# A change to a kernel

A Trainium2 kernel in raw Bass. Each change is traced through the code before it is run; then its result is given, and at the end why.

## The inputs

From the reference program:

~~~python
kernel_name = 'mk_xattn_seq_d4_seqx_r8_14e508'
~~~

The reference program's inputs, by name, type and shape:

~~~text
x: float32 [32, 64, 256]
ctx_2048: float32 [32, 64, 256]
mask_BxS2_bf1: bool [32, 64]
mask_BxS2_ik0: int32 [32, 64]
mask_1x1xSxS2_fc1: float32 [1, 1, 64, 64]
mask_Bx1xSxS2_ff1: float32 [32, 1, 64, 64]
L0_xattn_gamma: float32 [64]
L0_xattn_beta: float32 [64]
L0_xattn_Wq: float32 [512, 64]
L0_xattn_bq: float32 [512]
L0_xattn_Wkv: float32 [1024, 64]
L0_xattn_bkv: float32 [1024]
L0_xattn_Wo: float32 [64, 512]
L0_xattn_bo: float32 [64]
L1_xattn_Wq: float32 [256, 256]
L1_xattn_Wk: float32 [256, 256]
L1_xattn_Wv: float32 [256, 256]
L1_xattn_Wo: float32 [256, 256]
L1_xattn_ln_gamma: float32 [256]
L1_xattn_ln_beta: float32 [256]
L1_xattn_gate: float32 [1]
L2_xattn_q_w: float32 [256, 256]
L2_xattn_q_b: float32 [256]
L2_xattn_kv_w: float32 [256, 512]
L2_xattn_kv_b: float32 [512]
L2_xattn_out_w: float32 [256, 256]
L2_xattn_out_b: float32 [256]
L2_xattn_postnorm_w: float32 [256]
L2_xattn_mlp_w1: float32 [256, 1024]
L2_xattn_mlp_b1: float32 [1024]
L2_xattn_mlp_w2: float32 [1024, 256]
L2_xattn_mlp_b2: float32 [256]
L3_xattn_ln1_s: float32 [256]
L3_xattn_ln1_b: float32 [256]
L3_xattn_w_qkv: float32 [256, 768]
L3_xattn_b_qkv: float32 [768]
L3_xattn_w_ao: float32 [256, 256]
L3_xattn_b_ao: float32 [256]
L3_xattn_ln2_s: float32 [256]
L3_xattn_ln2_b: float32 [256]
L3_xattn_w_q: float32 [256, 256]
L3_xattn_b_q: float32 [256]
L3_xattn_w_kv: float32 [256, 512]
L3_xattn_b_kv: float32 [512]
L3_xattn_w_co: float32 [256, 256]
L3_xattn_b_co: float32 [256]
L3_xattn_ln3_s: float32 [256]
L3_xattn_ln3_b: float32 [256]
L3_xattn_w1: float32 [256, 1024]
L3_xattn_b1: float32 [1024]
L3_xattn_w2: float32 [1024, 256]
L3_xattn_b2: float32 [256]
~~~

## The kernel

This version passes the check below. Parts that the changes do not touch are left out, as marked.

~~~python
from contextlib import ExitStack
import numpy as np
import concourse.bass as bass
from concourse import mybir
F32 = mybir.dt.float32
F32R = mybir.dt.float32r
U8 = mybir.dt.uint8
I32 = mybir.dt.int32
ALU = mybir.AluOpType
ACT = mybir.ActivationFunctionType
AX = mybir.AxisListType
P = 128
NSEQ, S, D = 32, 64, 256
PAIRS = NSEQ // 2
KT = D // P
H0 = 8
HEADS, HD = 16, 16
HB = HEADS // KT
HID = 4 * D
MT = HID // P
NEG = -1.0e30
COLS = {}
# ... lines 23 to 28 left out
NCOLS = sum(n for _, n in COLS.values())
ROWS = ["l2_bo", "l2_b2", "l3_bao", "l3_bco", "l3_b2"]
WB = {"q0": (KT, D), "k0": (KT, D), "v0": (KT, D), "o0": (KT, D),
      "q1": (KT, D), "k1": (KT, D), "v1": (KT, D), "o1": (KT, D), "w1": (KT, HID), "w2": (MT, D)}
WC = dict(WB)
WCOLS = sum(a * b for a, b in WB.values())
def attention_fills(a, blocks):
    return ([(a, "s", f, c) for f in range(KT) for c in range(blocks)]
            + [x for f in range(KT) for x in [(a, "t", f, c) for c in range(blocks)] + [(a, "o", f)]]
            + [(a, "p")])
FILLS_B = (["xT", "nT0"] + [(0, "q"), (0, "k", 0), (0, "v", 0)] + attention_fills(0, 1) + ["x2T"]
           + [(1, "q"), (1, "k", 0), (1, "k", 1), (1, "v", 0), (1, "v", 1)] + attention_fills(1, 2)
           + ["nT1", "h0", "h1", "y"])
# ... lines 42 to 47 stand in the diff
    ctx = ExitStack()
    with ctx:
        sb = lambda name, shape, dt=F32: ctx.enter_context(nc.sbuf_tensor(name, shape, dt))
        bank = lambda name: ctx.enter_context(nc.psum_tensor(name, [P, 512], F32))
        sems = []
        def sem(name):
            sems.append(ctx.enter_context(nc.semaphore(name)))
            return sems[-1]
# ... lines 56 to 59 left out
        cols = sb("cols", [P, NCOLS])
        col = lambda name: cols[:, COLS[name][0]:COLS[name][0] + COLS[name][1]]
        gate = sb("gate", [P, 1])
        tanh_gate = sb("tanh_gate", [P, 1])
        bv_raw = sb("bv_raw", [S, H0])
# ... lines 65 to 68 left out
        out_bias0 = sb("out_bias0", [P, 1])
        wb = sb("wb", [P, WCOLS])
        wc = sb("wc", [P, WCOLS])
        def weights(tile, table):
            got, at = {}, 0
# ... lines 74 to 77 left out
        WBt, WCt = weights(wb, WB), weights(wc, WC)
        fold = sb("fold", [P, 20])
        FOLD = {"bk1": (0, KT), "bv1": (2, KT), "q3": (4, KT), "k3": (6, KT), "v3": (8, KT), "q4": (10, KT), "b1": (12, MT)}
        fcol = lambda name: fold[:, FOLD[name][0]:FOLD[name][0] + FOLD[name][1]]
# ... lines 82 to 107 stand in the diff
        rec_a = sb("rec_a", [P, 2, KT])
        x1 = sb("x1", [P, D])
        scores_bank = [bank("scores0"), bank("scores1")]
        transposed_bank = bank("transposed")
# ... lines 112 to 118 stand in the diff
            T = Stage()
            T.banks, T.fills, T.W = banks, {f: n for n, f in enumerate(fills)}, W
            t = lambda n, shape, dt=F32: sb(f"{name}_{n}", shape, dt)
            T.c = t("c", [P, D])
            T.stats, T.mv, T.eps, T.msq, T.rstd = t("stats", [P, 6]), t("mv", [P, 2]), t("eps", [P, 1]), t("msq", [P, 1]), t("rstd", [P, 1])
# ... lines 124 to 143 left out
        B = stage("b", [bank("b_bank0")], FILLS_B, 2, WBt)
        B.x2T = sb("b_x2T", [P, KT, P])
        C = stage("c", [bank("c_bank0"), bank("c_bank1")], FILLS_C, 1, WCt)
        def views(scratch, table):
            got, at = [], 0
# ... lines 149 to 152 left out
        rows, wq_raw, wk_raw, wo_raw = views(B.kblk[:, :, :, :, :, :].rearrange("p f c b h k -> p (f c b h k)"),
                                             ((P, len(ROWS), D), (P, H0, P), (P, H0, P), (S, H0, S)))
        wv_raw, spread = views(B.p[:, :, :].rearrange("p f k -> p (f k)"), ((S, H0, P), (P, 4 * KT, P)))
        spread = spread.rearrange("p (n k) q -> p n k q", k=KT)
# ... lines 157 to 162 left out
        m4_raw = sb("m4_raw", [P, S])
        m4_mul = sb("m4_mul", [P, S])
# ... lines 165 to 171 stand in the diff
            n = T.fills[name]
            i, k = n % len(T.banks), n // len(T.banks)
            if k:
                eng.wait_ge(T.free[i], k)
            return T.banks[i]
        def filled(T, ins, name):
            ins.then_inc(T.full[T.fills[name] % len(T.banks)], 1)
# ... lines 179 to 184 left out
        def bc(ap, axis, n):
            ap = ap.unsqueeze(axis)
            shape = list(ap.shape)
            shape[axis] = n
            return ap.to_broadcast(shape)
        mm = nc.tensor.matmul
        def load_a(sp, i):
# ... lines 192 to 211 stand in the diff
                sp.wait_ge(loaded, n)
                sp.sem_inc(setup["raw"], 1)
            @block.gpsimd
            def _(pool):
                pool.memset(ident[:, :], 0.0).then_inc(setup["zeros"], 1)
                pool.memset(head_mask[:, :], 1.0).then_inc(setup["zeros"], 1)
                pool.memset(mean_of_all[:, :], 1.0 / P).then_inc(setup["consts"], 1)
                pool.memset(minus_half[:, :], -0.5).then_inc(setup["consts"], 1)
                pool.memset(B.v[:, :, :, :, :, :], 0.0).then_inc(setup["consts"], 1)
                pool.memset(C.v[:, :, :, :, :, :], 0.0).then_inc(setup["consts"], 1)
                pool.wait_ge(setup["zeros"], 2)
                pool.affine_select(out=ident[:, :], in_=ident[:, :], compare_op=ALU.not_equal, fill=1.0,
                                   base=0, pattern=[[-1, P]], channel_multiplier=1).then_inc(setup["consts"], 1)
                pool.affine_select(out=head_mask[:, :], in_=head_mask[:, :], compare_op=ALU.is_ge, fill=0.0,
                                   base=0, pattern=[[-HD, HB]], channel_multiplier=1).then_inc(setup["zeros"], 1)
                pool.wait_ge(setup["zeros"], 3)
                pool.affine_select(out=head_mask[:, :], in_=head_mask[:, :], compare_op=ALU.is_ge, fill=0.0,
                                   base=HD - 1, pattern=[[HD, HB]], channel_multiplier=-1).then_inc(setup["consts"], 1)
            @block.tensor
            def _(pe):
                pe.wait_ge(setup["raw"], 1)
                for h in range(H0):
                    last = mm(scores_bank[0][:, h * S:(h + 1) * S], wv_raw[:, h, :], wo_raw[:, h, :], start=True, stop=True)
                last.then_inc(setup["mid_ps"], 1)
                for h in range(H0):
                    for half in range(2):
# ... lines 238 to 265 stand in the diff
                for n, (split, raw) in enumerate(((wq_split, wq_raw), (wk_split, wk_raw))):
                    dve.tensor_copy(split[:, :, :], raw[:, :, :]).then_inc(setup["step"], 1)
                    dve.wait_ge(setup["step"], n + 1)
                    dve.tensor_tensor(split[S:P, :, :], raw[S:P, :, :], split[S:P, :, :].bitcast(F32), ALU.subtract)
                dve.wait_ge(setup["mid_ps"], 2)
                dve.tensor_copy(wvo_hi[:, :], scores_bank[0][:, :]).then_inc(setup["step"], 1)
# ... lines 272 to 307 stand in the diff
                sp.dma_start(m1_raw[b * S:(b + 1) * S, :], dram["mask1"][bass.ds(2 * i + b, 1), :].rearrange("o k -> (o k)").partition_broadcast(S)).then_inc(loaded, 16)
                sp.dma_start(m2_raw[b * S:(b + 1) * S, :], dram["mask2"][bass.ds(2 * i + b, 1), :].rearrange("o k -> (o k)").partition_broadcast(S)).then_inc(loaded, 16)
            return 5 * 16
        def load_c(sp, i):
            sp.dma_start(C.c[:, :], dram["ctx"][pair(i)].rearrange("n c s -> (n c) s")).then_inc(loaded, 16)
            sp.dma_start(m4_raw[:, :], dram["mask4"][pair(i)].rearrange("n q k -> (n q) k")).then_inc(loaded, 16)
            return 2 * 16
        nc.all_engine_barrier(sems_to_clear=clear)
        def head_step(h, k=0.0):
            return 8 + 4.75 * h + k
        def pe_a():
            yield 1
            pe = nc.tensor
            pe.wait_ge(A["mv"], 2)
            mm(project_bank[:, 0:2], mean_of_all[:, :], mv_a[:, :, 0], start=True, stop=True).then_inc(A["mean_ps"], 1)
            yield 3
            pe.wait_ge(A["var"], 1)
            mm(project_bank[:, 2:4], mean_of_all[:, :], small_a[:, 3, :], start=True, stop=True).then_inc(A["var_ps"], 1)
            yield 6
            pe.wait_ge(A["csplit"], 1)
# ... lines 328 to 340 stand in the diff
                mm(project_bank[:, :], wq_split[:, h, :], x_hi[:, :, :], start=True, stop=False)
                mm(project_bank[:, :], wq_split[:, h, :], x_lo[:, :, :], start=False, stop=True).then_inc(A["q_ps"], 1)
            def project_keys(h):
                pe.wait_ge(A["q_lo"], h + 1)
                mm(project_bank[:, :], wk_split[:, h, :], c_hi[:, :, :], start=True, stop=False)
                mm(project_bank[:, :], wk_split[:, h, :], c_lo[:, :, :], start=False, stop=True).then_inc(A["k_ps"], 1)
            def score(h, n):
                pe.wait_ge(A["k_lo"], h + 1)
# ... lines 349 to 358 stand in the diff
                if n:
                    pe.wait_ge(A["pt0"], h + 1)
                elif h:
                    pe.wait_ge(A["pt1"], h)
                for qt in range(KT):
# ... lines 364 to 367 left out
            def attend(h):
                pe.wait_ge(A["pt0"], h + 1)
                pe.wait_ge(A["pt1"], h + 1)
                for kt in range(KT):
                    for n in range(2):
                        last = mm(attended_bank[n * S:(n + 1) * S, 0:D], v_a[:, n, kt, h * S:(h + 1) * S], pt_a[:, n, kt, :],
                                  start=h == 0 and kt == 0, stop=h == H0 - 1 and kt == KT - 1)
                last.then_inc(A["att"], 1)
            yield head_step(0)
            project(0)
            yield head_step(0, 0.5)
# ... lines 379 to 399 stand in the diff
            dve = nc.vector
            yield 0
            for n in range(2):
                dve.bn_stats(stats_a[:, n, :], x_dup[:, n, :]).then_inc(A["stats"], 1)
            dve.wait_ge(A["stats"], 2)
            for n in range(2):
                dve.bn_aggr(mv_a[:, n, :], stats_a[:, n, :]).then_inc(A["mv"], 1)
            yield 2
            mean, dev, sq, var, eps, scale, shift, bias = (small_a[:, j, :] for j in range(8))
            dve.wait_ge(A["mean_ps"], 1)
            dve.tensor_copy(mean, project_bank[:, 0:2]).then_inc(A["mean"], 1)
            dve.wait_ge(A["mean"], 1)
            dve.tensor_tensor(dev, mv_a[:, :, 0], mean, ALU.subtract).then_inc(A["dev"], 1)
            dve.wait_ge(A["dev"], 1)
            dve.tensor_tensor(sq, dev, dev, ALU.mult).then_inc(A["sq"], 1)
            dve.wait_ge(A["sq"], 1)
            dve.tensor_tensor(var, sq, mv_a[:, :, 1], ALU.add).then_inc(A["var"], 1)
            yield 4
            dve.wait_ge(A["chi"], 1)
# ... lines 419 to 424 stand in the diff
            dve.wait_ge(A["rstd"], 1)
            dve.tensor_scalar(scale, bias, col("l0_gamma"), None, ALU.mult).then_inc(A["scale"], 1)
            dve.wait_ge(A["scale"], 1)
            dve.tensor_tensor(shift, mean, scale, ALU.mult).then_inc(A["shift"], 1)
            dve.wait_ge(A["shift"], 1)
            dve.tensor_scalar(bias, shift, -1.0, col("l0_beta"), ALU.mult, ALU.add).then_inc(A["bias"], 1)
            dve.wait_ge(A["bias"], 1)
            for n in range(2):
# ... lines 433 to 449 stand in the diff
                dve.wait_ge(A["max"], 2 * h + n + 1)
                if h:
                    dve.wait_ge(A["exp"], 2 * h - 1 + n)
                dve.tensor_scalar(nmax_a[:, n, :], max_a[:, n, :], -(S ** -0.5), None, ALU.mult).then_inc(A["nmax"], 1)
            yield head_step(0, 0.25)
            low_queries(0)
            yield head_step(0, 0.75)
# ... lines 457 to 482 stand in the diff
            if b_runs:
                dve.wait_ge(B.full[0], 1)
                dve.wait_ge(B.s["res"], 1)
            dve.tensor_tensor(x1[:, :], attended_bank[:, 0:D], res_a[:, :], ALU.add).then_inc(A["x1"], 1)
        def act_a():
            act = nc.scalar
            yield 0
# ... lines 490 to 511 stand in the diff
                if h:
                    act.wait_ge(A["trans"], 2 * h - 1 + n)
                    act.wait_ge(A["rec"], 2 * h - 1 + n)
                for qt in range(KT):
                    last = act.activation(p_a[:, n, qt, :], scores_bank[n][:, qt * D:(qt + 1) * D], ACT.Exp, scale=S ** -0.5,
                                          bias=nmax_a[:, n, qt:qt + 1], accum_out=sum_a[:, n, qt:qt + 1])
                last.then_inc(A["exp"], 1)
            yield head_step(0, 0.25)
# ... lines 520 to 547 stand in the diff
            for h in range(H0):
                for n in range(2):
                    yield head_step(h, 2.25)
                    pool.wait_ge(A["rec"], 2 * h + n + 1)
                    for qt in range(KT):
                        last = pool.tensor_scalar(p_a[:, n, qt, :], p_a[:, n, qt, :], rec_a[:, n, qt:qt + 1], 1.0, ALU.mult, ALU.mult)
                    last.then_inc(A["prob"], 1)
# ... lines 555 to 558 left out
        B.blocks, C.blocks = (1, 2), (1, 1)
# ... lines 560 to 585 left out
        def pe_attention(T, a, base):
            pe, blocks = nc.tensor, T.blocks[a]
# ... lines 588 to 623 left out
        def dve_attention(T, a, base, masked):
            dve, blocks = nc.vector, T.blocks[a]
# ... lines 626 to 631 left out
            for f in range(KT):
                i = 2 * a + f + 1
                for c in range(blocks):
                    yield base + 1.5 + f + 0.5 * c
                    ps = wait_fill(T, dve, (a, "s", f, c))
                    ins = masked(c, ps[:, :].rearrange("p (h k) -> p h k", h=HB), view(f)[:, c, :, :])
# ... lines 638 to 675 left out
        def pool_keys(T, a, c, base, f):
            pool, blocks = nc.gpsimd, T.blocks[a]
# ... lines 678 to 684 left out
        def pool_attention(T, a, base, mask_add):
            pool, blocks = nc.gpsimd, T.blocks[a]
# ... lines 687 to 703 left out
            nc.gpsimd.tensor_tensor(T.res[:, :], src, row_bias[:, row, :], ALU.add).then_inc(T.s["res"], 1)
        def dve_norm(T, n, step, src, eps, rms=False):
# ... lines 706 to 711 left out
            mean, var = T.mv[:, 0:1], T.mv[:, 1:2]
            if rms:
                dve.scalar_tensor_tensor(T.msq[:, :], mean, mean, var, ALU.mult, ALU.add).then_inc(T.s["msq"], 1)
                dve.wait_ge(T.s["msq"], 1)
                var = T.msq[:, :]
            dve.tensor_scalar(T.eps[:, :], var, eps, None, ALU.add).then_inc(T.s["eps"], 1)
# ... lines 718 to 728 left out
            nc.gpsimd.tensor_tensor(T.rstd[:, :], T.eps[:, :], minus_half[:, 0:1], ALU.pow).then_inc(T.s["rstd"], 1)
# ... lines 730 to 746 left out
        def dve_bias(T, step, name, dst, bias):
# ... lines 748 to 750 left out
            ins = nc.vector.tensor_tensor(dst, ps[:, 0:n * P].rearrange("p (m t) -> p m t", t=P), bc(bias, 2, P), ALU.add)
            release(T, ins, name)
        def pe_mlp(T, n, step):
            pe = nc.tensor
            for half in range(2):
                yield step + 1.5 * half
                written(T, pe, f"nT{n}")
                ps = fill_bank(T, pe, f"h{half}")
                for m in range(MT // 2):
                    cols_ = slice((half * MT // 2 + m) * P, (half * MT // 2 + m + 1) * P)
# ... lines 761 to 771 stand in the diff
            for half in range(2):
                m = half * MT // 2
                yield from dve_bias(T, step + 0.7 + 1.5 * half, f"h{half}", T.hid[:, m:m + MT // 2, :], bias[:, m:m + MT // 2])
            yield step + 6
            ps = wait_fill(T, nc.vector, "y")
            nc.vector.wait_ge(T.s["res"], 3)
# ... lines 778 to 785 left out
        def pe_b():
# ... lines 787 to 815 left out
        def dve_b(c_runs):
# ... lines 817 to 841 left out
        def act_b():
            yield from act_copy(B, 1, "xT", B.xT[:, :, :], 2 * D)
            yield from act_norm(B, 0, 0)
            yield from act_copy(B, 3.8, (0, "q"), B.qT[:, :, :], D)
            yield from act_values(B, 0, 0, 4.8)
            yield from act_attention(B, 0, 5)
            yield from act_copy(B, 16.5, "x2T", B.x2T[:, :, :], D)
            for c in range(2):
                yield from act_values(B, 1, c, 18.8 + 0.5 * c)
            yield from act_attention(B, 1, 19)
            yield from act_norm(B, 1, 30)
            yield from act_mlp(B, 34)
        def pool_b():
            yield from pool_residual(B, 0, 0, x1[:, :], 0, lambda pool: None)
            yield from pool_norm(B, 0, 0)
            yield from pool_attention(B, 0, 5, None)
            yield from pool_residual(B, 1, 16.5, B.mid[:, 0, :], 1, lambda pool: written(B, pool, (0, "p")))
            yield from pool_attention(B, 1, 19, None)
            yield from pool_norm(B, 1, 30)
            yield from pool_residual(B, 2, 31.5, B.mid[:, 0, :], 2, lambda pool: written(B, pool, (1, "p")))
        def pe_c():
            pe = nc.tensor
            yield 0
            pe_transposes(C, "xT", [C.c])
            yield from pe_norm(C, 0, 0)
            yield 3.5
            written(C, pe, "nT0")
            pe_project_T(C, (0, "q"), C.W["q0"], C.xnT)
            yield 4
            pe_project_T(C, (0, "k", 0), C.W["k0"], C.xnT)
            yield 4.5
            pe_values(C, (0, "v", 0), C.W["v0"], C.xnT)
            yield from pe_attention(C, 0, 5)
            yield from pe_norm(C, 1, 16)
            yield 19.5
            written(C, pe, "nT1")
            pe_project_T(C, (1, "q"), C.W["q1"], C.xnT)
            yield 20
            written(C, pe, "xT")
            pe_project_T(C, (1, "k", 0), C.W["k1"], C.xT)
            yield 20.5
            pe_values(C, (1, "v", 0), C.W["v1"], C.xT)
            yield from pe_attention(C, 1, 21)
            yield from pe_norm(C, 2, 32)
            yield from pe_mlp(C, 2, 36)
        def dve_c():
# ... lines 888 to 906 left out
        def act_c():
            yield from act_copy(C, 1, "xT", C.xT[:, 0:KT, :], D)
            yield from act_norm(C, 0, 0)
            yield from act_values(C, 0, 0, 4.8)
            yield from act_attention(C, 0, 5)
            yield from act_norm(C, 1, 16)
            yield from act_values(C, 1, 0, 20.8)
            yield from act_attention(C, 1, 21)
            yield from act_norm(C, 2, 32)
            yield from act_mlp(C, 36)
        def pool_c():
            yield from pool_residual(C, 0, 0, x3[:, :], 3, lambda pool: None)
            yield from pool_norm(C, 0, 0)
            yield from pool_attention(C, 0, 5, self_add)
            yield from pool_residual(C, 1, 16.5, C.mid[:, 0, :], 4, lambda pool: written(C, pool, (0, "p")))
            yield from pool_norm(C, 1, 16)
            yield 20
            nc.gpsimd.wait_ge(C.s["mask"], 2)
# ... lines 925 to 947 stand in the diff
                        sp.sem_inc(stored, 16)
                    if b and a:
                        sp.wait_ge(B.full[0], 1)
                        sp.wait_ge(B.s["xn"], 1)
                        sp.wait_ge(B.s["mask"], 2)
                    if a:
                        n += load_b(sp, i)
                    if c and b:
                        sp.wait_ge(C.full[0], 1)
                        sp.wait_ge(C.s["mask"], 2)
                    if b:
                        n += load_c(sp, i - 1)
# ... lines 960 to 966 stand in the diff
                    if c:
# ... lines 968 to 983 stand in the diff
        body(2, True, True, True, store=False)
        with nc.Fori(3, PAIRS - 1) as i:
# ... lines 986 to 989 left out
        with nc.Block() as block:
            @block.sync
            def _(sp):
                sp.dma_start(out[pair(PAIRS - 1)].rearrange("n c s -> (n c) s"), y_out[:, :]).then_inc(stored, 16)
                sp.wait_ge(stored, 16)
# ... lines 995 to 999 left out
def kernel(**inputs):
# ... lines 1001 to 1004 left out
    col = lambda v: np.ascontiguousarray(v.reshape(-1, P).T)
# ... lines 1006 to 1037 left out
    dram = {n[3:]: nc.dram_tensor(n, a.shape, mybir.dt.from_np(a.dtype), kind="ExternalInput").ap() for n, a in arrays.items()}
# ... lines 1039 to 1042 left out
~~~

## The check

Each version is built for the chip and then run in the instruction-level simulator with its race detector on. The run must end, and the outputs must be finite and agree with the reference within bounds. A version can fail by a data race, a semaphore race, a deadlock, NaN or inf, wrong values, a read of memory that it has not written, or a refusal by the build. The simulator fills memory that was never written with NaN and refuses most reads of bytes that still belong to an earlier tile.

## Change 1, to the kernel above

~~~diff
--- before.py
+++ after.py
@@ -42,6 +42,26 @@
 FILLS_C = (["xT", "nT0"] + [(0, "q"), (0, "k", 0), (0, "v", 0)] + attention_fills(0, 1)
            + ["nT1"] + [(1, "q"), (1, "k", 0), (1, "v", 0)] + attention_fills(1, 1)
            + ["nT2", "h0", "h1", "y"])
+ORDER = {}
+LENGTH = {"a": 47.0, "b": 41.0, "c": 43.0, "s": 47.0}
+def weave(engine, programs):
+    if engine in ORDER and "s" not in programs:
+        for program in programs.values():
+            next(program)
+        for stage in ORDER[engine]:
+            if stage in programs:
+                next(programs[stage], None)
+        return
+    waiting = []
+    for name, program in programs.items():
+        waiting.append([next(program) / LENGTH[name], name, program])
+    while waiting:
+        first = min(waiting, key=lambda w: (w[0], w[1]))
+        step = next(first[2], None)
+        if step is None:
+            waiting.remove(first)
+        else:
+            first[0] = max(first[0], step / LENGTH[first[1]])
 class Stage:
     pass
 def build(nc, dram, out):
@@ -82,26 +102,24 @@
         row_bias = sb("row_bias", [P, 6, D])
         self_mul = sb("self_mul", [P, S])
         self_add = sb("self_add", [P, S])
-        self_raw = sb("self_raw", [P, S])
         x_dup = sb("x_dup", [P, 2, D])
         c_dup = sb("c_dup", [P, 2, D])
-        x_nat = sb("x_nat", [P, D])
         res_a = sb("res_a", [P, D])
         stats_a = sb("stats_a", [P, 2, 6])
         mv_a = sb("mv_a", [P, 2, 2])
         small_a = sb("small_a", [P, 8, 2])
-        xn_a = sb("xn_a", [P, 2, D])
         x_hi = sb("x_hi", [P, 2, D], F32R)
         x_lo = sb("x_lo", [P, 2, D], F32R)
         c_hi = sb("c_hi", [P, 2, D], F32R)
         c_lo = sb("c_lo", [P, 2, D], F32R)
-        c_split = sb("c_split", [P, 2, D], F32R)
-        q_split = sb("q_split", [P, 2, D], F32R)
-        k_hi = sb("k_hi", [P, 2, D], F32R)
-        k_lo = sb("k_lo", [P, 2, D], F32R)
+        q_split = sb("q_split", [P, 2, 2, D], F32R)
+        k_hi = sb("k_hi", [P, 2, 2, D], F32R)
+        k_lo = sb("k_lo", [P, 2, 2, D], F32R)
+        c_split = k_hi[:, 1, :, :]
         v_a = sb("v_a", [P, 2, KT, H0 * S])
         p_a = sb("p_a", [P, 2, KT, D])
         pt_a = sb("pt_a", [P, 2, KT, D])
+        xn_a = pt_a[:, 0, :, :]
         max_a = sb("max_a", [P, 2, KT])
         nmax_a = sb("nmax_a", [P, 2, KT])
         sum_a = sb("sum_a", [P, 2, KT])
@@ -112,7 +130,7 @@
         project_bank = bank("project")
         attended_bank = bank("attended")
         A = {n: sem("a_" + n) for n in (
-            "stats", "mv", "mean_ps", "mean", "dev", "sq", "var", "var_ps", "eps", "rstd", "scale", "shift", "bias",
+            "x_in",             "stats", "mv", "mean_ps", "mean", "dev", "sq", "var", "var_ps", "eps", "rstd", "scale", "shift", "bias",
             "norm", "xhi", "xlo", "chi", "clo", "csplit", "v_ps", "v_sb", "q_ps", "q_hi", "q_lo", "k_ps", "k_hi",
             "k_lo", "scores", "max", "nmax", "exp", "rec", "prob", "trans", "pt0", "pt1", "att", "res", "x1")}
         def stage(name, banks, fills, blocks, W):
@@ -165,7 +183,7 @@
         m4_add = sb("m4_add", [P, S])
         loaded = sem("loaded")
         stored = sem("stored")
-        setup = {n: sem("setup_" + n) for n in ("consts", "zeros", "raw", "fold_ps", "fold", "mid_ps", "mid", "step", "tanh", "scaled", "spread", "row_ps", "row")}
+        setup = {n: sem("setup_" + n) for n in ("consts", "zeros", "raw", "weights", "fold_ps", "fold", "mid_ps", "mid", "step", "tanh", "scaled", "spread", "row_ps", "row")}
         clear = range(min(s.num for s in sems), max(s.num for s in sems) + 1)
         assert len(clear) == len(sems)
         def fill_bank(T, eng, name):
@@ -192,20 +210,15 @@
             for dup in range(2):
                 sp.dma_start(x_dup[dup * S:(dup + 1) * S, :, :], dram["x"][pair(i)].rearrange("n c s -> c n s")).then_inc(loaded, 16)
                 sp.dma_start(c_dup[dup * S:(dup + 1) * S, :, :], dram["ctx"][pair(i)].rearrange("n c s -> c n s")).then_inc(loaded, 16)
-            sp.dma_start(x_nat[:, :], dram["x"][pair(i)].rearrange("n c s -> (n c) s")).then_inc(loaded, 16)
-            return 5 * 16
+            return 4 * 16
         def pair(i):
             return bass.ds(2 * i, 2)
         with nc.Block() as block:
             @block.sync
             def _(sp):
                 n = 0
-                for dst, src in ((cols[:, :], dram["cols"]), (rows[:, :, :], dram["rows"].partition_broadcast(P)),
-                                 (gate[:, :], dram["gate"].partition_broadcast(P)),
-                                 (wq_raw[:, :, :], dram["wq0"]), (wk_raw[:, :, :], dram["wk0"]),
-                                 (wv_raw[:, :, :], dram["wv0"]), (wo_raw[:, :, :], dram["wo0"]), (bv_raw[:, :], dram["bv0"]),
-                                 (self_raw[0:S, :], dram["self_mask"]), (self_raw[S:P, :], dram["self_mask"]),
-                                 (wb[:, :], dram["wb"]), (wc[:, :], dram["wc"])):
+                for dst, src in ((cols[:, :], dram["cols"]), (wq_raw[:, :, :], dram["wq0"]), (wk_raw[:, :, :], dram["wk0"]),
+                                 (wv_raw[:, :, :], dram["wv0"]), (wo_raw[:, :, :], dram["wo0"]), (bv_raw[:, :], dram["bv0"])):
                     sp.dma_start(dst, src).then_inc(loaded, 16)
                     n += 16
                 n += load_a(sp, 0)
@@ -238,28 +251,6 @@
                         last = mm(scores_bank[1][half * S:(half + 1) * S, 0:1], wo_raw[:, h, :], bv_raw[:, h:h + 1],
                                   start=h == 0, stop=h == H0 - 1)
                 last.then_inc(setup["mid_ps"], 1)
-                at = 0
-                for W, name, beta, n in ((WBt, "k0", "l1_b", KT), (WBt, "v0", "l1_b", KT), (WCt, "q0", "l3_b1n", KT),
-                                         (WCt, "k0", "l3_b1n", KT), (WCt, "v0", "l3_b1n", KT), (WCt, "q1", "l3_b2n", KT),
-                                         (WCt, "w1", "l3_b3n", MT)):
-                    for m in range(n):
-                        for k in range(KT):
-                            last = mm(project_bank[:, at:at + 1], W[name][:, k, m * P:(m + 1) * P], col(beta)[:, k:k + 1],
-                                      start=k == 0, stop=k == KT - 1)
-                        at += 1
-                last.then_inc(setup["fold_ps"], 1)
-                pe.wait_ge(setup["spread"], 4)
-                pe.wait_ge(setup["scaled"], 9)
-                for n, (W, name) in enumerate(((WBt, "o0"), (WBt, "o1"), (WCt, "o0"), (WCt, "o1"))):
-                    ps = (transposed_bank, attended_bank)[n % 2]
-                    for k in range(KT):
-                        last = mm(ps[:, (n // 2) * D:(n // 2 + 1) * D], spread[:, n, k, :], W[name][:, k, :],
-                                  start=k == 0, stop=k == KT - 1)
-                    last.then_inc(setup["row_ps"], 1)
-            @block.scalar
-            def _(act):
-                act.wait_ge(setup["raw"], 1)
-                nc.scalar.activation(tanh_gate[:, :], gate[:, :], ACT.Tanh).then_inc(setup["tanh"], 1)
             @block.vector
             def _(dve):
                 dve.wait_ge(setup["raw"], 1)
@@ -272,36 +263,6 @@
                 dve.wait_ge(setup["step"], 3)
                 dve.tensor_tensor(wvo_lo[:, :], scores_bank[0][:, :], wvo_hi[:, :].bitcast(F32), ALU.subtract)
                 dve.tensor_tensor(out_bias0[:, :], scores_bank[1][:, 0:1], col("l0_bo"), ALU.add)
-                dve.tensor_scalar(self_mul[:, :], self_raw[:, :], HD ** -0.5, None, ALU.mult)
-                dve.tensor_scalar(self_add[:, :], self_raw[:, :], 10000.0, -10000.0, ALU.mult, ALU.add)
-                dve.wait_ge(setup["fold_ps"], 1)
-                for name, base in (("bk1", None), ("bv1", None), ("q3", "l3_bqkv"), ("q4", "l3_bq"), ("b1", "l3_b1")):
-                    at = FOLD[name][0]
-                    n = 3 * KT if name == "q3" else FOLD[name][1]
-                    if base:
-                        ins = dve.tensor_tensor(fold[:, at:at + n], project_bank[:, at:at + n], col(base), ALU.add)
-                    else:
-                        ins = dve.tensor_copy(fold[:, at:at + n], project_bank[:, at:at + n])
-                    ins.then_inc(setup["fold"], 1)
-                dve.wait_ge(setup["fold"], 5)
-                for n, vec in enumerate((fcol("bv1"), col("l2_bv"), fcol("v3"), col("l3_bv"))):
-                    dve.tensor_copy(spread[:, n, :, :], bc(vec, 2, P)).then_inc(setup["spread"], 1)
-                dve.wait_ge(setup["tanh"], 1)
-                for W, name, g in ((WBt, "k0", "l1_g"), (WBt, "v0", "l1_g"), (WBt, "w1", "l2_post"), (WCt, "q0", "l3_g1"),
-                                   (WCt, "k0", "l3_g1"), (WCt, "v0", "l3_g1"), (WCt, "q1", "l3_g2"), (WCt, "w1", "l3_g3")):
-                    for k in range(KT):
-                        last = dve.tensor_scalar(W[name][:, k, :], W[name][:, k, :], col(g)[:, k:k + 1], None, ALU.mult)
-                    last.then_inc(setup["scaled"], 1)
-                dve.tensor_scalar(WBt["o0"], WBt["o0"], tanh_gate[:, :], None, ALU.mult).then_inc(setup["scaled"], 1)
-                dve.wait_ge(setup["row_ps"], 4)
-                for at, n, base in ((0, 0, None), (1, 1, "l2_bo"), (3, 2, "l3_bao"), (4, 3, "l3_bco")):
-                    ps = (transposed_bank, attended_bank)[n % 2][:, (n // 2) * D:(n // 2 + 1) * D]
-                    if base:
-                        dve.tensor_tensor(row_bias[:, at, :], ps, rows[:, ROWS.index(base), :], ALU.add)
-                    else:
-                        dve.tensor_copy(row_bias[:, at, :], ps)
-                dve.tensor_copy(row_bias[:, 2, :], rows[:, ROWS.index("l2_b2"), :])
-                dve.tensor_copy(row_bias[:, 5, :], rows[:, ROWS.index("l3_b2"), :])
         def load_b(sp, i):
             sp.dma_start(B.c[:, :], dram["ctx"][pair(i)].rearrange("n c s -> (n c) s")).then_inc(loaded, 16)
             for b in range(2):
@@ -328,13 +289,15 @@
             pe.wait_ge(A["eps"], 1)
             for n in range(2):
                 for kt in range(KT):
+                    if n or kt:
+                        yield 6
                     ps = (*scores_bank, transposed_bank, project_bank)[2 * n + kt]
                     lhs = c_split[:, n, kt * P:(kt + 1) * P]
                     mm(ps[:, :], lhs, wvo_hi[:, :], start=True, stop=False)
                     mm(ps[:, :], lhs, wvo_lo[:, :], start=False, stop=True).then_inc(A["v_ps"], 1)
-            pe.wait_ge(A["v_sb"], 4)
             def project(h):
                 if h == 0:
+                    pe.wait_ge(A["v_sb"], 4)
                     pe.wait_ge(A["xlo"], 1)
                 else:
                     pe.wait_ge(A["k_lo"], h)
@@ -349,10 +312,10 @@
                 if h:
                     pe.wait_ge(A["exp"], 2 * h - 1 + n)
                 for qt in range(KT):
-                    lhs = q_split[:, n, qt * P:(qt + 1) * P]
+                    lhs = q_split[:, h % 2, n, qt * P:(qt + 1) * P]
                     ps = scores_bank[n][:, qt * D:(qt + 1) * D]
-                    mm(ps, lhs, k_hi[:, n, :], start=True, stop=False)
-                    last = mm(ps, lhs, k_lo[:, n, :], start=False, stop=True)
+                    mm(ps, lhs, k_hi[:, h % 2, n, :], start=True, stop=False)
+                    last = mm(ps, lhs, k_lo[:, h % 2, n, :], start=False, stop=True)
                 last.then_inc(A["scores"], 1)
             def transpose(h, n):
                 pe.wait_ge(A["prob"], 2 * h + n + 1)
@@ -379,21 +342,27 @@
             project_keys(0)
             yield head_step(0, 1)
             score(0, 0)
+            yield head_step(0, 1)
             score(0, 1)
+            yield head_step(0, 1.2)
+            project(1)
+            yield head_step(0, 1.5)
+            project_keys(1)
             for h in range(H0):
                 if h + 1 < H0:
-                    yield head_step(h, 1.75)
-                    project(h + 1)
-                    yield head_step(h, 2.5)
-                    project_keys(h + 1)
+                    for n in range(2):
+                        yield head_step(h, 3 + 0.2 * n)
+                        score(h + 1, n)
                 yield head_step(h, 3.5)
                 transpose(h, 0)
+                if h + 2 < H0:
+                    yield head_step(h, 3.8)
+                    project(h + 2)
                 yield head_step(h, 4)
                 transpose(h, 1)
-                if h + 1 < H0:
-                    yield head_step(h, 4.75)
-                    score(h + 1, 0)
-                    score(h + 1, 1)
+                if h + 2 < H0:
+                    yield head_step(h, 4.6)
+                    project_keys(h + 2)
                 yield head_step(h, 5.25)
                 attend(h)
         def dve_a(b_runs):
@@ -419,6 +388,7 @@
             dve.tensor_tensor(c_lo[:, :, :], c_dup[:, :, :], c_hi[:, :, :].bitcast(F32), ALU.subtract).then_inc(A["clo"], 1)
             dve.tensor_copy(c_split[0:S, :, :], c_dup[0:S, :, :])
             dve.tensor_tensor(c_split[S:P, :, :], c_dup[S:P, :, :], c_hi[S:P, :, :].bitcast(F32), ALU.subtract).then_inc(A["csplit"], 1)
+            yield 4.2
             dve.wait_ge(A["var_ps"], 1)
             dve.tensor_scalar(eps, project_bank[:, 2:4], 1e-5, None, ALU.add).then_inc(A["eps"], 1)
             yield 5
@@ -433,17 +403,17 @@
                 dve.tensor_scalar(xn_a[:, n, :], x_dup[:, n, :], scale[:, n:n + 1], bias[:, n:n + 1], ALU.mult, ALU.add).then_inc(A["norm"], 1)
             yield 7
             dve.wait_ge(A["xhi"], 1)
-            dve.tensor_tensor(x_lo[:, :, :], xn_a[:, :, :], x_hi[:, :, :].bitcast(F32), ALU.subtract).then_inc(A["xlo"], 1)
+            dve.tensor_tensor(x_lo[:, :, :], xn_a, x_hi[:, :, :].bitcast(F32), ALU.subtract).then_inc(A["xlo"], 1)
             def low_queries(h):
                 dve.wait_ge(A["q_hi"], h + 1)
-                dve.scalar_tensor_tensor(q_split[S:P, :, :], project_bank[S:P, :], col("l0_bq")[S:P, h:h + 1],
-                                         q_split[S:P, :, :].bitcast(F32), ALU.add, ALU.subtract).then_inc(A["q_lo"], 1)
+                dve.scalar_tensor_tensor(q_split[S:P, h % 2, :, :], project_bank[S:P, :], col("l0_bq")[S:P, h:h + 1],
+                                         q_split[S:P, h % 2, :, :].bitcast(F32), ALU.add, ALU.subtract).then_inc(A["q_lo"], 1)
             def low_keys(h):
                 dve.wait_ge(A["k_hi"], h + 1)
-                if h:
-                    dve.wait_ge(A["scores"], 2 * h)
-                dve.scalar_tensor_tensor(k_lo[:, :, :], project_bank[:, :], col("l0_bk")[:, h:h + 1],
-                                         k_hi[:, :, :].bitcast(F32), ALU.add, ALU.subtract).then_inc(A["k_lo"], 1)
+                if h > 1:
+                    dve.wait_ge(A["scores"], 2 * (h - 1))
+                dve.scalar_tensor_tensor(k_lo[:, h % 2, :, :], project_bank[:, :], col("l0_bk")[:, h:h + 1],
+                                         k_hi[:, h % 2, :, :].bitcast(F32), ALU.add, ALU.subtract).then_inc(A["k_lo"], 1)
             def maxima(h, n):
                 dve.wait_ge(A["scores"], 2 * h + n + 1)
                 dve.tensor_reduce(max_a[:, n, :], scores_bank[n][:, :].rearrange("p (q k) -> p q k", q=KT), AX.X, ALU.max).then_inc(A["max"], 1)
@@ -457,26 +427,32 @@
             low_keys(0)
             yield head_step(0, 1.25)
             maxima(0, 0)
+            yield head_step(0, 1.25)
             maxima(0, 1)
+            yield head_step(0, 1.4)
+            low_queries(1)
+            yield head_step(0, 1.8)
+            low_keys(1)
             for h in range(H0):
-                yield head_step(h, 2)
                 for n in range(2):
+                    yield head_step(h, 2)
                     dve.wait_ge(A["exp"], 2 * h + n + 1)
                     dve.reciprocal(rec_a[:, n, :], sum_a[:, n, :]).then_inc(A["rec"], 1)
                 if h + 1 < H0:
-                    yield head_step(h, 2.25)
-                    low_queries(h + 1)
-                    yield head_step(h, 3)
-                    low_keys(h + 1)
+                    for n in range(2):
+                        yield head_step(h, 3.2 + 0.2 * n)
+                        maxima(h + 1, n)
+                if h + 2 < H0:
+                    yield head_step(h, 4)
+                    low_queries(h + 2)
                 yield head_step(h, 4.5)
                 dve.wait_ge(A["trans"], 2 * h + 2)
                 if h:
                     dve.wait_ge(A["att"], h)
                 dve.tensor_copy(pt_a[:, 1, :, :], transposed_bank[:, :].rearrange("p (k q) -> p k q", k=KT)).then_inc(A["pt1"], 1)
-                if h + 1 < H0:
+                if h + 2 < H0:
                     yield head_step(h, 5)
-                    maxima(h + 1, 0)
-                    maxima(h + 1, 1)
+                    low_keys(h + 2)
             yield head_step(H0, 2)
             dve.wait_ge(A["att"], H0)
             dve.wait_ge(A["res"], 1)
@@ -490,22 +466,23 @@
             act.activation(c_hi[:, :, :], c_dup[:, :, :], ACT.Copy).then_inc(A["chi"], 1)
             yield 6
             act.wait_ge(A["norm"], 2)
-            act.activation(x_hi[:, :, :], xn_a[:, :, :], ACT.Copy).then_inc(A["xhi"], 1)
+            act.activation(x_hi[:, :, :], xn_a, ACT.Copy).then_inc(A["xhi"], 1)
             for n in range(2):
                 for kt in range(KT):
+                    yield 6.2
                     act.wait_ge(A["v_ps"], 2 * n + kt + 1)
                     act.activation(v_a[:, n, kt, :], (*scores_bank, transposed_bank, project_bank)[2 * n + kt][:, :], ACT.Copy).then_inc(A["v_sb"], 1)
             def high_queries(h):
                 act.wait_ge(A["q_ps"], h + 1)
-                if h:
-                    act.wait_ge(A["scores"], 2 * h)
-                act.activation(q_split[:, :, :], project_bank[:, :].rearrange("p (n s) -> p n s", n=2), ACT.Identity,
+                if h > 1:
+                    act.wait_ge(A["scores"], 2 * (h - 1))
+                act.activation(q_split[:, h % 2, :, :], project_bank[:, :].rearrange("p (n s) -> p n s", n=2), ACT.Identity,
                                bias=col("l0_bq")[:, h:h + 1]).then_inc(A["q_hi"], 1)
             def high_keys(h):
                 act.wait_ge(A["k_ps"], h + 1)
-                if h:
-                    act.wait_ge(A["scores"], 2 * h)
-                act.activation(k_hi[:, :, :], project_bank[:, :].rearrange("p (n s) -> p n s", n=2), ACT.Identity,
+                if h > 1:
+                    act.wait_ge(A["scores"], 2 * (h - 1))
+                act.activation(k_hi[:, h % 2, :, :], project_bank[:, :].rearrange("p (n s) -> p n s", n=2), ACT.Identity,
                                bias=col("l0_bk")[:, h:h + 1]).then_inc(A["k_hi"], 1)
             def exponentials(h, n):
                 act.wait_ge(A["nmax"], 2 * h + n + 1)
@@ -520,28 +497,35 @@
             high_queries(0)
             yield head_step(0, 0.75)
             high_keys(0)
+            yield head_step(0, 1.3)
+            high_queries(1)
             yield head_step(0, 1.5)
             exponentials(0, 0)
+            yield head_step(0, 1.5)
             exponentials(0, 1)
+            yield head_step(0, 1.7)
+            high_keys(1)
             for h in range(H0):
-                if h + 1 < H0:
-                    yield head_step(h, 2)
-                    high_queries(h + 1)
-                    yield head_step(h, 2.75)
-                    high_keys(h + 1)
                 yield head_step(h, 3.75)
                 act.wait_ge(A["trans"], 2 * h + 1)
                 if h:
                     act.wait_ge(A["att"], h)
                 act.activation(pt_a[:, 0, :, :], transposed_bank[:, :].rearrange("p (k q) -> p k q", k=KT), ACT.Copy).then_inc(A["pt0"], 1)
+                if h + 2 < H0:
+                    yield head_step(h, 3.9)
+                    high_queries(h + 2)
                 if h + 1 < H0:
-                    yield head_step(h, 5.5)
-                    exponentials(h + 1, 0)
-                    exponentials(h + 1, 1)
+                    for n in range(2):
+                        yield head_step(h, 4.1 + 0.4 * n)
+                        exponentials(h + 1, n)
+                if h + 2 < H0:
+                    yield head_step(h, 4.8)
+                    high_keys(h + 2)
         def pool_a():
             pool = nc.gpsimd
             yield 0
-            pool.tensor_scalar(res_a[:, :], x_nat[:, :], out_bias0[:, :], 1.0, ALU.add, ALU.mult).then_inc(A["res"], 1)
+            pool.wait_ge(A["x_in"], 16)
+            pool.tensor_scalar(res_a[:, :], res_a[:, :], out_bias0[:, :], 1.0, ALU.add, ALU.mult).then_inc(A["res"], 1)
             yield 4.5
             pool.wait_ge(A["eps"], 1)
             pool.tensor_tensor(small_a[:, 7, :], small_a[:, 4, :], minus_half[:, :], ALU.pow).then_inc(A["rstd"], 1)
@@ -761,11 +745,12 @@
                     for k in range(KT):
                         last = mm(ps[:, m * P:(m + 1) * P], T.W["w1"][:, k, cols_], T.xnT[:, k, :], start=k == 0, stop=k == KT - 1)
                 filled(T, last, f"h{half}")
-            yield step + 4
-            ps = fill_bank(T, pe, "y")
             for m in range(MT):
                 if m % (MT // 2) == 0:
+                    yield step + 4 + 1.5 * (m > 0)
                     pe.wait_ge(T.s["hid"], 2 * m // MT + 1)
+                    if m == 0:
+                        ps = fill_bank(T, pe, "y")
                 last = mm(ps[:, 0:D], T.hid[:, m, :], T.W["w2"][:, m, :], start=m == 0, stop=m == MT - 1)
             filled(T, last, "y")
         def dve_mlp(T, step, bias, dst, ready):
@@ -925,23 +910,93 @@
             yield from pool_attention(C, 1, 21, m4_add)
             yield from pool_residual(C, 2, 32.5, C.mid[:, 1, :], 5, lambda pool: written(C, pool, (1, "p")))
             yield from pool_norm(C, 2, 32)
-        LENGTH = {"a": 47.0, "b": 41.0, "c": 43.0}
-        def weave(*stages):
-            waiting = []
-            for name, program in stages:
-                waiting.append([next(program) / LENGTH[name], name, program])
-            while waiting:
-                first = min(waiting, key=lambda w: (w[0], w[1]))
-                step = next(first[2], None)
-                if step is None:
-                    waiting.remove(first)
+        def load_s(sp):
+            for dst, src in ((wb[:, :], dram["wb"]), (wc[:, :], dram["wc"]), (rows[:, :, :], dram["rows"].partition_broadcast(P)),
+                             (gate[:, :], dram["gate"].partition_broadcast(P)),
+                             (self_mul[0:S, :], dram["self_mask"]), (self_mul[S:P, :], dram["self_mask"])):
+                sp.dma_start(dst, src).then_inc(setup["weights"], 16)
+        WEIGHTS = 6 * 16
+        row_banks = C.banks
+        def pe_s():
+            pe = nc.tensor
+            at = 0
+            for n, (W, name, beta, blocks) in enumerate((
+                    (WBt, "k0", "l1_b", KT), (WBt, "v0", "l1_b", KT), (WCt, "q0", "l3_b1n", KT), (WCt, "k0", "l3_b1n", KT),
+                    (WCt, "v0", "l3_b1n", KT), (WCt, "q1", "l3_b2n", KT), (WCt, "w1", "l3_b3n", MT))):
+                yield 20 + 0.5 * n
+                pe.wait_ge(setup["weights"], WEIGHTS)
+                for m in range(blocks):
+                    for k in range(KT):
+                        last = mm(B.banks[0][:, at:at + 1], W[name][:, k, m * P:(m + 1) * P], col(beta)[:, k:k + 1],
+                                  start=k == 0, stop=k == KT - 1)
+                    at += 1
+            last.then_inc(setup["fold_ps"], 1)
+            for n, (W, name) in enumerate(((WBt, "o0"), (WBt, "o1"), (WCt, "o0"), (WCt, "o1"))):
+                yield 41 + 0.5 * n
+                pe.wait_ge(setup["spread"], 4)
+                pe.wait_ge(setup["scaled"], 9)
+                ps = row_banks[n % 2]
+                for k in range(KT):
+                    last = mm(ps[:, (n // 2) * D:(n // 2 + 1) * D], spread[:, n, k, :], W[name][:, k, :],
+                              start=k == 0, stop=k == KT - 1)
+                last.then_inc(setup["row_ps"], 1)
+        def act_s():
+            yield 22
+            nc.scalar.wait_ge(setup["weights"], WEIGHTS)
+            nc.scalar.activation(tanh_gate[:, :], gate[:, :], ACT.Tanh).then_inc(setup["tanh"], 1)
+        def dve_s():
+            dve = nc.vector
+            yield 22
+            dve.wait_ge(setup["weights"], WEIGHTS)
+            dve.tensor_scalar(self_add[:, :], self_mul[:, :], 10000.0, -10000.0, ALU.mult, ALU.add).then_inc(setup["step"], 1)
+            dve.wait_ge(setup["step"], 1)
+            dve.tensor_scalar(self_mul[:, :], self_mul[:, :], HD ** -0.5, None, ALU.mult)
+            yield 25
+            dve.wait_ge(setup["fold_ps"], 1)
+            for name, base in (("bk1", None), ("bv1", None), ("q3", "l3_bqkv"), ("q4", "l3_bq"), ("b1", "l3_b1")):
+                at = FOLD[name][0]
+                n = 3 * KT if name == "q3" else FOLD[name][1]
+                if base:
+                    ins = dve.tensor_tensor(fold[:, at:at + n], project_bank[:, at:at + n], col(base), ALU.add)
                 else:
-                    first[0] = max(first[0], step / LENGTH[first[1]])
+                    ins = dve.tensor_copy(fold[:, at:at + n], project_bank[:, at:at + n])
+                ins.then_inc(setup["fold"], 1)
+            yield 26
+            dve.wait_ge(setup["fold"], 5)
+            for n, vec in enumerate((fcol("bv1"), col("l2_bv"), fcol("v3"), col("l3_bv"))):
+                dve.tensor_copy(spread[:, n, :, :], bc(vec, 2, P)).then_inc(setup["spread"], 1)
+            for n, (W, name, g) in enumerate(((WBt, "k0", "l1_g"), (WBt, "v0", "l1_g"), (WBt, "w1", "l2_post"), (WCt, "q0", "l3_g1"),
+                               (WCt, "k0", "l3_g1"), (WCt, "v0", "l3_g1"), (WCt, "q1", "l3_g2"), (WCt, "w1", "l3_g3"))):
+                yield 27 + 1.5 * n
+                for k in range(KT):
+                    last = dve.tensor_scalar(W[name][:, k, :], W[name][:, k, :], col(g)[:, k:k + 1], None, ALU.mult)
+                last.then_inc(setup["scaled"], 1)
+            yield 39
+            dve.wait_ge(setup["tanh"], 1)
+            dve.tensor_scalar(WBt["o0"], WBt["o0"], tanh_gate[:, :], None, ALU.mult).then_inc(setup["scaled"], 1)
+            yield 46
+            dve.wait_ge(setup["row_ps"], 4)
+            for at, n, base in ((0, 0, None), (1, 1, "l2_bo"), (3, 2, "l3_bao"), (4, 3, "l3_bco")):
+                ps = row_banks[n % 2][:, (n // 2) * D:(n // 2 + 1) * D]
+                if base:
+                    dve.tensor_tensor(row_bias[:, at, :], ps, rows[:, ROWS.index(base), :], ALU.add)
+                else:
+                    dve.tensor_copy(row_bias[:, at, :], ps)
+            dve.tensor_copy(row_bias[:, 2, :], rows[:, ROWS.index("l2_b2"), :])
+            dve.tensor_copy(row_bias[:, 5, :], rows[:, ROWS.index("l3_b2"), :])
+        def running(runs, **programs):
+            return {name: program() for name, program in programs.items() if name in runs}
         def body(i, a, b, c, load_next=True, store=True):
+            first = not b and not c
+            runs = "a" * a + "b" * b + "c" * c + "s" * first
             with nc.Block() as block:
                 @block.sync
                 def _(sp):
                     n = 0
+                    if a:
+                        sp.dma_start(res_a[:, :], dram["x"][pair(i)].rearrange("n c s -> (n c) s")).then_inc(A["x_in"], 16)
+                    if first:
+                        load_s(sp)
                     if c and store:
                         sp.dma_start(out[pair(i - 3)].rearrange("n c s -> (n c) s"), y_out[:, :]).then_inc(stored, 16)
                     elif c:
@@ -960,7 +1015,6 @@
                     if a and load_next:
                         sp.wait_ge(A["csplit"], 1)
                         sp.wait_ge(A["norm"], 2)
-                        sp.wait_ge(A["res"], 1)
                         n += load_a(sp, i + 1)
                     if n:
                         sp.wait_ge(loaded, n)
@@ -968,16 +1022,16 @@
                         sp.wait_ge(stored, 16)
                 @block.gpsimd
                 def _(pool):
-                    weave(*[("a", pool_a())] * a, *[("b", pool_b())] * b, *[("c", pool_c())] * c)
+                    weave("pool", running(runs, a=pool_a, b=pool_b, c=pool_c))
                 @block.tensor
                 def _(pe):
-                    weave(*[("a", pe_a())] * a, *[("b", pe_b())] * b, *[("c", pe_c())] * c)
+                    weave("pe", running(runs, a=pe_a, b=pe_b, c=pe_c, s=pe_s))
                 @block.scalar
                 def _(act):
-                    weave(*[("a", act_a())] * a, *[("b", act_b())] * b, *[("c", act_c())] * c)
+                    weave("act", running(runs, a=act_a, b=act_b, c=act_c, s=act_s))
                 @block.vector
                 def _(dve):
-                    weave(*[("a", dve_a(b))] * a, *[("b", dve_b(c))] * b, *[("c", dve_c())] * c)
+                    weave("dve", running(runs, a=lambda: dve_a(b), b=lambda: dve_b(c), c=dve_c, s=dve_s))
             nc.all_engine_barrier(sems_to_clear=clear)
         body(0, True, False, False)
         body(1, True, True, False)
~~~

### Trace

1. The hunks in the diff's order.
- `weave` moves to module level. `ORDER` is empty, so the sorted merge by `step / LENGTH` is used. A setup program "s" of length 47 is added.
- Buffers: `self_raw` and `x_nat` go. `xn_a` becomes `pt_a[:, 0]`, and `c_split` becomes `k_hi[:, 1]`. `q_split`, `k_hi` and `k_lo` get a parity axis.
- Semaphores `x_in` and `weights` are added.
- `load_a` issues four DMAs. Setup loads only `cols` and the raw head weights. The fold, row, tanh and scale work leaves the setup blocks.
- `pe_a`, `dve_a` and `act_a` are reordered so that projection runs two heads ahead. `pool_a` updates `res_a` in place.
- `pe_mlp` takes the "y" bank after the first `hid` wait.
- `load_s`, `pe_s`, `act_s` and `dve_s` are added. They touch `B.banks[0]`, `C.banks`, `project_bank`, `fold`, `spread`, `wb`, `wc` and `row_bias`.
- `body` runs "s" together with "a" when b and c are false, that is in `body(0, True, False, False)`.

2. Aliases. Does `c_split` on `k_hi[:, 1]` get overwritten too early? PE reads `c_split` for the V products, then runs `project(0)`. `high_keys(1)` waits `k_ps` ≥ 2, raised by a later matmul. The Trainium skill's TensorE page says matmuls start and complete in program order, so the V reads are over. `xn_a` on `pt_a[:, 0]` is read by ACT for `x_hi` and by DVE for `x_lo`. PE's `project(0)` waits `xlo` ≥ 1, and the first `pt0` copy comes through `trans` after that. Both close.

3. Parity buffers. `high_queries(1)` writes slot 1 with no wait, and nothing used that slot for queries before. `high_queries(2)` reuses slot 0 and waits `scores` ≥ 2, both scores of head 0. For h = 7 the wait is 12, which covers heads 0 to 5, and head 5 is the last user of slot 1. `low_keys` has the same count `2 * (h - 1)`. `score` reads slot `h % 2` after `k_lo` ≥ h + 1. This closes.

4. Is there a cycle at the start of the head pipeline? PE at offsets 1.2 and 1.5 runs `project(1)` and `project_keys(1)`. The latter needs `q_lo` ≥ 2, which DVE issues at 1.4 after ACT's `high_queries(1)` at 1.3, which needs PE's 1.2. DVE's `maxima(0, n)` at 1.25 needs scores issued at 1. ACT's `high_keys(1)` at 1.7 follows exponentials whose `nmax` comes from 1.25. No cycle shows.

5. `res_a`: the DMA raises `x_in` by 16 and `pool_a` waits 16 before its in-place update. DVE waits `res` before `x1`. Across bodies the all-engine barrier separates them. `load_a` no longer reads or writes `x_nat`, so the dropped `res` wait had nothing left to protect. This closes.

6. `load_s` raises `weights` by six times 16. PE, ACT and DVE each wait `WEIGHTS` = 96, the full count, so no partial count can pass. `self_mul` is read for `self_add`, then rescaled after `setup["step"]` reaches 1. `rows` and `spread` share bytes with B's buffers, and B does not run in body 0. This closes.

7. The fold. PE writes `mm(B.banks[0][:, at:at + 1], W[name]...)` for 20 columns and raises `fold_ps`. DVE then reads `project_bank[:, at:at + n]`. Are these one bank? B is built with `[bank("b_bank0")]`, and `project_bank = bank("project")` is a separate allocation. The product is in `b_bank0`, but the read is of `project`. In the removed code both sides named `project_bank`; only the writer was changed. The row products do agree: both sides use `row_banks = C.banks`.

8. What else touches `project_bank` around that read? Stage a and "s" both have length 47, so plain step numbers compare.
- PE: `project(h + 2)` sits at `head_step(h, 3.8)` = 11.8 + 4.75h, and `project_keys(h + 2)` at 12.6 + 4.75h. For h = 2 these are heads 4 at 21.3 and 22.1. The last fold group is at 20 + 0.5·6 = 23. `project(5)` is at 26.05.
- DVE: `low_keys(4)` is at `head_step(2, 5)` = 22.5, the reciprocals of head 3 at 24.25, the fold reads at 25, `maxima(4, n)` at 25.45 and 25.65, and `low_queries(5)` at 26.25.

So the fold reads come after `fold_ps` and before the DVE work for head 5. `project_bank` then holds the keys of head 4, so `bk1`, `bv1`, `q3`, `q4` and `b1` would be built from unrelated numbers.

9. Is PE's `project(5)` held until the fold reads finish? Its own wait is `pe.wait_ge(A["k_lo"], h)` with 5, which is `low_keys(4)`, issued before the fold reads. The PE work between 23 and 26.05 is `attend(2)` at about 23.25, `score(4, n)` at 25.25 and 25.45, and `transpose(3, 0)` at 25.75. `score(4, n)` needs `k_lo` ≥ 5 and `exp` of head 3. `transpose(3, 0)` needs `prob` ≥ 7, hence `rec` ≥ 7 from 24.25, and `pt1` ≥ 3 from DVE at 22. `attend(2)` needs `pt0` ≥ 3 and `pt1` ≥ 3. None of these counts comes from a DVE instruction after the fold reads.

The increments of the fold reads go to `setup["fold"]`, which only DVE waits on before `spread`. `spread` is waited on by PE at 41, far later in its queue. So PE may write all 512 columns of `project_bank` with the query of head 5 while DVE reads columns 0 to 19. The two engines share bank and partitions with no edge. The Trainium skill's PSUM page treats a TensorE write with a VectorE read of one bank and quadrant as a collision, and no arbitration covers it.

10. Could the opposite order hide it, with `fold_ps` ordering earlier writes? It orders `project_keys(4)` before the read, and `low_keys(4)` shows ACT's read finished. The later side, `project(5)`, is loose, and that suffices.

11. Remaining places. The scaled writes of `wb` and `wc` follow `fold_ps`, so the fold products read the raw weights first. PE's row products wait `scaled` ≥ 9 (eight groups plus `o0`), which matches. DVE at 46 waits `row_ps` ≥ 4, issued by PE at 41 to 42.5, so no cycle shows. In `pe_mlp` the later `fill_bank` for "y" still precedes its first matmul. The net growth in SBUF is small.

12. Weighing. Certain on every schedule: the fold biases come from the wrong bank, so values would be wrong at the end. Met sooner, in body 0 with the race detector on, is the unordered pair of DVE's fold read and PE's `project(5)` write on `project_bank`. The forecast is a data race, with wrong values behind it if the detector misses the pair.

Verdict before the run: it fails with a data race (chance of passing: 3 in 100).

### Result

The version failed with a data race.

~~~text
PsumBankConflict: PSUM bank conflict (core 0): DVE READ(project) and the earlier PE WRITE(project) both use PSUM bank 3, partitions 0-31, and nothing orders them: the earlier instruction is PE instruction #176 and engine DVE is only synchronized with PE instructions through #162.
Prior Instruction I-436 :  PE Matmult out=[dt.float32@project_set:[[512, 128], [1, 512]]] in=[dt.float32r@x_lo_set:[[512, 128], [1, 512]], dt.float32r@wq_split_set+640:[[1024, 128], [1, 128]]] start_tensor_calc=False stop_tensor_calc=True tile_size=(128, 128) tile_position=(0, 0)  update:S[a_q_ps]++1
Current Instruction I-868 : DVE TensorCopy wait:S[setup_fold_ps]>=1 out=[dt.float32@fold_set:[[20, 128], [1, 2]]] in=[dt.float32@project_set:[[512, 128], [1, 2]]]  update:S[setup_fold]++1
  Fil
~~~

## Trying a fix

Steps 7 to 9 found it. I-868 is `dve_s` copying `bk1` from `project`; I-436 is `project(5)`, since offset 640 is five blocks of 128. DVE's knowledge, through #162, stops short of PE #176. Both fold reads must name `B.banks[0]`. The message is cut after "Fil".

~~~diff
--- before.py
+++ after.py
@@ -958,7 +958,7 @@
                 n = 3 * KT if name == "q3" else FOLD[name][1]
                 if base:
-                    ins = dve.tensor_tensor(fold[:, at:at + n], project_bank[:, at:at + n], col(base), ALU.add)
+                    ins = dve.tensor_tensor(fold[:, at:at + n], B.banks[0][:, at:at + n], col(base), ALU.add)
                 else:
-                    ins = dve.tensor_copy(fold[:, at:at + n], project_bank[:, at:at + n])
+                    ins = dve.tensor_copy(fold[:, at:at + n], B.banks[0][:, at:at + n])
                 ins.then_inc(setup["fold"], 1)
             yield 26
~~~

The fold reads now take the bank that PE filled, after `fold_ps` on its last product. Stage b does not run in body 0, and the barrier precedes its first use of that bank, so no other writer meets the reads. No count, order or space total changes. The remaining risk is a second fault that the first one hid in the reordered heads, the row products or the left-out lines; the printed waits show none. Chance of passing: 90 in 100.

The patched version passed the check.

The pass confirms that both fold reads belong on `B.banks[0]`, and it covers the aliases, parity counts and row products under this check; the patched version was not run on a chip. The patch cures the fault: it adds no wait and gives up no part of the change. The two lines are the two branches of one `if`, and no other printed reader of the fold products names `project_bank`.

## Why change 1 failed

The deciding rule is in the message and in the Trainium skill's PSUM page: TensorE and VectorE on one bank and quadrant at once collide without arbitration. The wait on `fold_ps` orders the read behind the matmul that raised it and the matmuls before that one; it does not hold back `project(5)`, which comes later in PE's queue and writes the bank that the read names.

Before the change, the fold products were written to and read from `project_bank` in the setup block, and `all_engine_barrier` stood between them and the head loop.

A chip risks that collision, and would get wrong biases on any schedule.

The trace in hindsight. Steps 7 and 9 decided it: the bank mismatch, then the missing edge to `project(5)`.

Step 9 is false in "`attend(2)` at about 23.25": `head_step(2, 5.25)` is 8 + 9.5 + 5.25 = 22.75, before the last fold group at 23. The finding stands.

Step 8 is false for this run in "`project_bank` then holds the keys of head 4": the message calls the `project(5)` write the earlier access.

Step 3 is false in "writes slot 1 with no wait": `high_queries(1)` waits `q_ps` ≥ 2 and skips only the `scores` wait.

Step 1 is false in "Setup loads only `cols` and the raw head weights": the setup block also loads `bv_raw` and still calls `load_a(sp, 0)`. Nothing later rests on it.

Step 12's wrong values were not run to an output; the patched version has neither fault.

To carry over. When setup work moves into a loop body and its PSUM bank is renamed, check that the consumer names the same bank as the producer behind its semaphore, and list who else writes the old bank at that time.
